# A change to a kernel

A Trainium2 kernel in raw Bass. Each change is traced through the code before it is run; then its result is given, and at the end why.

## The inputs

From the reference program:

~~~python
kernel_name = 'mk_recurrent_d1_jaxref_r4_57a778'
~~~

The reference program's inputs, by name, type and shape:

~~~text
L0_attn_x: float32 [16, 512, 256]
L0_attn_ln0_w: float32 [256]
L0_attn_ln0_b: float32 [256]
L0_attn_ln1_w: float32 [256]
L0_attn_ln1_b: float32 [256]
L0_attn_ln2_w: float32 [256]
L0_attn_ln2_b: float32 [256]
L0_attn_time_decay: float32 [256]
L0_attn_time_first: float32 [256]
L0_attn_tmk: float32 [256]
L0_attn_tmv: float32 [256]
L0_attn_tmr: float32 [256]
L0_attn_Wk: float32 [256, 256]
L0_attn_Wv: float32 [256, 256]
L0_attn_Wr: float32 [256, 256]
L0_attn_Wo: float32 [256, 256]
L0_attn_cmk: float32 [256]
L0_attn_cmr: float32 [256]
L0_attn_Wfk: float32 [1024, 256]
L0_attn_Wfr: float32 [256, 256]
L0_attn_Wfv: float32 [256, 1024]
L0_ffn_Wg: float32 [256, 8]
L0_ffn_W1: float32 [8, 256, 512]
L0_ffn_W2: float32 [8, 512, 256]
~~~

## The kernel

This version passes the check below. Parts that the changes do not touch are left out, as marked.

~~~python
from contextlib import ExitStack
import concourse.bass as bass
from concourse import mybir
F32 = mybir.dt.float32
I32 = mybir.dt.int32
ALU = mybir.AluOpType
ACT = mybir.ActivationFunctionType
AX_X = mybir.AxisListType.X
ds = bass.ds
P = 128
ROUTER_ROUNDS = 3
BIT_ROUND = 4
SELECT_ROUND = BIT_ROUND + 7
LIST_ROUND = SELECT_ROUND + 1
RING = 6
R_PEXP, R_COUNTS, R_SEL, R_ONEHOT, R_KEPT, R_ALL = 9, 13, 18, 30, 31, 54
PARAMS = ["ln1_w", "ln1_b", "ln2_w", "ln2_b", "decay", "first", "tmk", "tmv", "tmr", "cmk", "cmr"]
class Steps:
# ... lines 19 to 21 left out
    def then(self, ins):
        ins.then_inc(self.sem, 1)
        self.k += 1
        return self.k
    def wait(self, k=None):
        self.eng.wait_ge(self.sem, self.run * self.per_run + (self.k if k is None else k))
        if not isinstance(self.run, int):
            self.eng.sem_inc(self.waited)
    def end(self):
        assert self.k == self.per_run, (self.k, self.per_run)
def rwkv_times_moe(nc, x, xT, vec, ln0_w, ln0_b, WkT, WvT, WrT, WoT, WfkT, WfrT, WfvT, Wg, W1, W2,
                   consts, tile_iota, token_ids, pad_rows, sorted_list, xs_rows, out):
    T, C = x.shape
    SEQ = 512
    NB = T // SEQ
    CH = C // P
    J = SEQ // P
    NTILE = T // P
    HID = WfkT.shape[1]
    HC = HID // P
    E, _, F = W1.shape
    FK = F // P
    CAP = max(1, T // E)
# ... lines 45 to 53 stand in the diff
        def sem(name):
            return ctx.enter_context(nc.semaphore(name))
        s_ring = sb("s_ring", [P, 4 * J * C])
        vecs = sb("vecs", [P, CH, len(PARAMS)])
        V = {n: i for i, n in enumerate(PARAMS)}
        wneg = sb("wneg", [P, CH])
        uneg = sb("uneg", [P, CH])
        w0_bc = sb("w0_bc", [P, C])
        b0_bc = sb("b0_bc", [P, C])
        cst = sb("cst", [P, 5, P])
        ident, esum, eprefix, prefix, ones = (cst[:, i, :] for i in range(5))
        stats0 = sb("stats0", [P, NTILE, 2])
        info = sb("info", [P, NTILE, 4])
        place = sb("place", [P, NTILE], I32)
        expert_at = sb("expert_at", [1, NT], I32)
        stats_cur = sb("stats_cur", [P, J, 2])
        place_cur = sb("place_cur", [P, LT], I32)
        info_cur = sb("info_cur", [P, LT, 4], I32)
        bnst = sb("bnst", [P, J, 6])
        bnst0 = sb("bnst0", [P, J, 6])
        mv0 = sb("mv0", [P, J, 2])
        mv1 = sb("mv1", [P, J, 2])
        mv2 = sb("mv2", [P, J, 2])
        cf1 = sb("cf1", [P, 2, J])
        cf2 = sb("cf2", [P, 2, J])
        lnw1 = sb("lnw1", [P, 2, J])
        lnw2 = sb("lnw2", [P, 2, J])
        minus_half = sb("minus_half", [P, NTILE])
        ARENA = 33800
        arena = sb("arena", [P, ARENA])
        at = [0]
        def part(n):
            at[0] += n
            assert at[0] <= ARENA
# ... lines 88 to 103 left out
        hn = part(J * C).rearrange("p (j c) -> p j c", j=J)
        x_in = part(J * C).rearrange("p (j c) -> p j c", j=J)
        mixB = part(2 * CH * SEQ).rearrange("p (m c t) -> p m c t", m=2, c=CH)
        kf2 = part(HC * SEQ).rearrange("p (h t) -> p h t", h=HC)
        sigf = part(J * C)
        wk, wv, wr, wo, wfr = (part(CH * C).rearrange("p (k n) -> p k n", k=CH) for _ in range(5))
        wfk = part(CH * HID).rearrange("p (k n) -> p k n", k=CH)
        wfv = part(HC * C).rearrange("p (k n) -> p k n", k=HC)
        DESK = 10240
        desk = sb("desk", [P, DESK])
# ... lines 114 to 116 left out
        NE = NTILE * E
        def routing(n=NE):
            nonlocal ra
            ra += n
            assert ra <= DESK
            return desk[:, ra - n:ra]
        logits, probs, work, pexp, selT, oneT, win, mask8 = (routing() for _ in range(8))
        small = routing(8 * NTILE)
        mvA = routing(2 * NTILE)
# ... lines 126 to 128 left out
        gate = routing(NTILE)
        reset = routing(NE)
        ids_sb = routing(NTILE).bitcast(I32)
# ... lines 132 to 137 left out
        def ring(n, depth):
            rc[0] += n * depth
            assert rc[0] <= moe_end
            return [arena[:, rc[0] - n * (d + 1):rc[0] - n * d] for d in range(depth)]
        rows = ring(2 * C, RING)
        xn_t = ring(C, 2)
        xnT = [a.rearrange("p (k t) -> p k t", k=CH) for a in ring(C, 2)]
        w1_t = [a.rearrange("p (k f) -> p k f", k=CH) for a in ring(CH * F, 2)]
        hT_t = [a.rearrange("p (f t) -> p f t", f=FK) for a in ring(F, 2)]
        th_t = ring(C, 2)
# ... lines 148 to 154 stand in the diff
        psR = ctx.enter_context(nc.psum_tensor("psR", [P, 512], F32))
        names = """waited params_in ident_in consts_in xa_in0 xa_in1 xta_in0 xta_in1 weights_in proj_w_in wg_in halved
        a_step a_stats logits_done logits_kept wg_mean wg_ready decay_exp pool_const columns_set
        var_ready pow_ready bit_step bit_counted bit_summed route_step route_pe route_exp_in route_exp_out
        probs_turned routed pads_out list_cur list_scattered list_in w1_in w2_in
        x_in x_out s_out fetched x0_ready scaled0 embedded moments_step ln1_stats cf1_ready hn1_ready tr1_done
# ... lines 161 to 169 stand in the diff
        def wait_run(eng, s, value):
            eng.wait_ge(s, value)
            if not isinstance(value, int):
                eng.sem_inc(S["waited"])
        xT_k = xT.rearrange("(k p) t -> p k t", p=P)
        xrows = x.rearrange("(n p) c -> p n c", p=P)
        xs_store = xs_rows.rearrange("(n p) c -> p n c", p=P)
        y_ps = [psM[:, 2, 0:C], psR[:, 0:C]]
        def steps(eng, step):
            for t in range(-3, RING):
                step(t, t % RING, t // RING)
            with eng.Fori(1, NT // RING - 1) as g:
                for i in range(RING):
                    step(RING * g + i, i, g)
            for t in range(NT - RING, NT):
                step(t, t % RING, t // RING)
        block = ctx.enter_context(nc.Block())
        @block.sync
        def _(sp):
            def load_tokens(n):
                if n >= 2:
                    sp.wait_ge(S["a_stats"], n - 1)
                sp.dma_start(xa[n % 2], xrows[:, n * J:(n + 1) * J, :]).then_inc(S[f"xa_in{n % 2}"], 16)
            def load_channels(n):
                if n >= 2:
                    sp.wait_ge(S["logits_done"], n - 1)
                sp.dma_start(xta[n % 2], xT_k[:, :, n * SEQ:(n + 1) * SEQ]).then_inc(S[f"xta_in{n % 2}"], 16)
            def load_weights(ready, *pairs):
                for w_sb, w_dram in pairs:
                    sp.dma_start(w_sb, w_dram.rearrange("(k p) n -> p k n", p=P)).then_inc(S[ready], 16)
            load_tokens(0)
            load_tokens(1)
            sp.dma_start(x_in, xrows[:, 0:J, :]).then_inc(S["x_in"], 16)
            sp.dma_start(vecs[:], vec.rearrange("(c p) n -> p c n", p=P)).then_inc(S["params_in"], 16)
            sp.dma_start(w0_bc[:], ln0_w.partition_broadcast(P)).then_inc(S["params_in"], 16)
            sp.dma_start(b0_bc[:], ln0_b.partition_broadcast(P)).then_inc(S["params_in"], 16)
            load_tokens(2)
            load_tokens(3)
            sp.dma_start(cst[:], consts[:, 0:5 * P].rearrange("p (i q) -> p i q", i=5)).then_inc(S["ident_in"], 16)
            load_weights("proj_w_in", (wk, WkT), (wv, WvT), (wr, WrT))
            sp.dma_start(wg_sb.rearrange("p (k e) -> p k e", k=CH),
# ... lines 211 to 214 left out
            sp.dma_start(erev, consts[:, 5 * P:5 * P + E]).then_inc(S["consts_in"], 16)
            sp.dma_start(iota_sb[0:1, :], tile_iota).then_inc(S["consts_in"], 16)
            sp.dma_start(ids_sb, token_ids).then_inc(S["consts_in"], 16)
            sp.dma_start(sorted_list, pad_rows).then_inc(S["pads_out"], 16)
            def load_x(b):
                sp.dma_start(x_in, xrows[:, ds(b * J, J), :]).then_inc(S["x_in"], 16)
                store_x(b)
            def store_x(b):
                wait_run(sp, S["x_in"], b * 16 + 16)
                sp.dma_start(xs_store[:, ds(b * J, J), 0:C], x_in).then_inc(S["x_out"], 16)
            def x_free(b):
                wait_run(sp, S["x0_ready"], b)
                wait_run(sp, S["x_out"], b * 16)
            def store_s(b):
                wait_run(sp, S["s_done"], b + 1)
                sp.dma_start(xs_store[:, ds(b * J, J), C:2 * C],
                             tile_row(b).rearrange("p (j c) -> p j c", j=J)).then_inc(S["s_out"], 16)
            store_x(0)
            for b in range(ROUTER_ROUNDS):
# ... lines 234 to 242 left out
            store_s(0)
            with sp.Fori(4, NB) as b:
                x_free(b)
                wait_run(sp, S["s_out"], (b - 3) * 16)
                load_x(b)
                store_s(b - 3)
            sp.wait_ge(S["routed"], 1)
            for e in range(E):
# ... lines 251 to 265 stand in the diff
            pool.memset(minus_half[:], -0.5).then_inc(S["pool_const"], 1)
            pool.wait_ge(S["pool_const"], 1)
            mv = mvA.rearrange("p (n s) -> p n s", s=2)
            sv = small.rearrange("p (k n) -> p k n", n=NTILE)
            def norm_scales(g):
                st = Steps(pool, S["pow_ready"], 8, g, S["waited"])
                n = slice(g * 4 * J, (g + 1) * 4 * J)
                mean, var, half = mv[:, n, 0], mv[:, n, 1], minus_half[:, n]
                scale0, offset0, r, offset = stats0[:, n, 0], stats0[:, n, 1], info[:, n, 2], info[:, n, 3]
# ... lines 275 to 277 left out
                st.then(pool.tensor_tensor(r, sv[:, 0, n], half, ALU.pow))
# ... lines 279 to 282 left out
                st.then(pool.tensor_tensor(sv[:, 3, n], sv[:, 1, n], r, ALU.mult))
                st.wait()
                st.then(pool.tensor_scalar(sv[:, 4, n], sv[:, 3, n], EPS, 1.0, ALU.add, ALU.mult))
                st.wait()
                st.then(pool.tensor_tensor(sv[:, 5, n], sv[:, 4, n], half, ALU.pow))
                st.wait()
                st.then(pool.tensor_tensor(scale0, sv[:, 5, n], r, ALU.mult))
                st.wait()
# ... lines 291 to 302 stand in the diff
                st = Steps(pool, S[step], 2, b, S["waited"])
                wait_run(pool, S[stats], b + 1)
                pool.tensor_scalar(lnw[:, 0], mv[:, :, 1], EPS, 1.0, ALU.add, ALU.mult)
                st.then(pool.tensor_scalar(lnw[:, 1], mv[:, :, 0], -1.0, 0.0, ALU.mult, ALU.add))
                st.wait()
                st.then(pool.tensor_tensor(cf[:, 0], lnw[:, 0], minus_half[:, 0:J], ALU.pow))
                st.wait()
                pool.tensor_tensor(cf[:, 1], lnw[:, 1], cf[:, 0], ALU.mult).then_inc(S[ready], 1)
                st.end()
            def embed(b):
# ... lines 313 to 315 left out
                over_j = lambda a: a[:].rearrange("p (o c) -> p o c", o=1).to_broadcast([P, J, C])
# ... lines 317 to 331 left out
            def residual2(b):
                wait_run(pool, S["s_mult"], b + 1)
                xs = tile_row(b)
                pool.tensor_tensor(xs, xs, sigf, ALU.add).then_inc(S["s_done"], 1)
            def rstd1(b):
                rstd(b, "ln1_stats", mv1, lnw1, cf1, "rstd1_step", "cf1_ready")
            def rstd2(b):
                rstd(b, "ln2_stats", mv2, lnw2, cf2, "rstd2_step", "cf2_ready")
# ... lines 340 to 353 stand in the diff
            mix_r1(0)
            for b in range(ROUTER_ROUNDS):
                round_(b, b > 0)
                norm_scales(b + 1)
            with pool.Fori(ROUTER_ROUNDS, LIST_ROUND) as b:
                round_(b)
            round_(LIST_ROUND, listing=True)
# ... lines 361 to 376 stand in the diff
            pool.wait_ge(S["mixr2_done"], NB)
            for i in range(RING):
# ... lines 379 to 388 stand in the diff
                    gather(RING * g + (RING + i), i)
            for i in range(RING):
                scatter(NT - RING + i, i)
            for i in range(RING):
                pool.wait_ge(S[f"rows_out{i}"], 16 * (NT // RING))
        @block.scalar
        def _(act):
            act.wait_ge(S["params_in"], 48)
            act.activation(wneg[:], vecs[:, :, V["decay"]], ACT.Exp).then_inc(S["decay_exp"], 1)
            def norm0(b):
# ... lines 399 to 402 left out
                for j in range(J):
                    ins = act.activation(hn[:, j], x_in[:, j], ACT.Identity,
                                         scale=stats_cur[:, j, 0:1], bias=stats_cur[:, j, 1:2])
                ins.then_inc(S["x0_ready"], 1)
            def norm(b, cf, cf_ready, ready):
                wait_run(act, S[cf_ready], b + 1)
                xs = tile_row(b)
                for j in range(J):
                    ins = act.activation(hn[:, j], xs[:, j * C:(j + 1) * C], ACT.Identity,
                                         scale=cf[:, 0, j:j + 1], bias=cf[:, 1, j:j + 1])
                ins.then_inc(S[ready], 1)
            def affine(b, tr_done, w, bias, ready):
                wait_run(act, S[tr_done], b + 1)
                for c in range(CH):
                    act.activation(hT[:, c, 1:SEQ + 1], psT[:, c, :], ACT.Identity,
                                   scale=vecs[:, c, V[w]:V[w] + 1], bias=vecs[:, c, V[bias]:V[bias] + 1]
# ... lines 419 to 434 left out
            def take_kvr(b, lo, hi):
                if lo == 0 and not (isinstance(b, int) and b == 0):
                    wait_run(act, S["att_done"], 2 * b)
                for u in range(lo, hi):
                    act.wait_ge(S["proj_done"], b * (3 * CH) + (u + 1))
                    dst, src = kvs[:, u // CH, u % CH, :], psM[:, u % 3, :]
                    if u // CH == 2:
                        act.activation(dst, src, ACT.Tanh, scale=0.5).then_inc(S["kvr_ready"], 1)
                    else:
                        act.activation(dst, src, ACT.Copy).then_inc(S["kvr_ready"], 1)
            def exps(b, c):
# ... lines 446 to 450 left out
                act.activation(E2[c], E2[c], ACT.Exp, scale=-1.0).then_inc(S["exp_done"], 1)
            def relu(b, h):
                if h == 0:
                    wait_run(act, S["tr2_done"], b + 1)
                act.wait_ge(S["kf_done"], b * HC + (h + 1))
                act.activation(kf2[:, h], psM[:, h % 3, :], ACT.Relu).then_inc(S["relu_done"], 1)
            def square(b, h):
                act.wait_ge(S["relu_done"], b * HC + (h + 1))
                act.activation(kf2[:, h], kf2[:, h], ACT.Square).then_inc(S["sq_done"], 1)
            def sigmoid_fr(b):
                if not (isinstance(b, int) and b == 0):
                    wait_run(act, S["s_done"], b)
                for u in range(2):
                    act.wait_ge(S["fr_done"], 2 * b + (u + 1))
                    act.activation(sigf[:, u * 512:(u + 1) * 512], psM[:, (HC + u) % 3, :],
                                   ACT.Tanh, scale=0.5).then_inc(S["sigf_done"], 1)
# ... lines 467 to 471 left out
            def round_(b, ffn, ahead, softmax=False):
                if ahead:
                    norm0(b + 1)
                exps(b, 0)
                if ffn:
                    relus(b - 1, 0, 2)
                exps(b, 1)
                if softmax:
                    act.wait_ge(S["route_exp_in"], 1)
                    act.activation(probs, logits, ACT.Exp).then_inc(S["route_exp_out"], 1)
                if ffn:
                    relus(b - 1, 2, HC)
                    square(b - 1, HC - 1)
                if ahead:
                    norm1(b + 1)
                if ffn:
                    sigmoid_fr(b - 1)
                if ahead:
                    affine1(b + 1)
                    take_kvr(b + 1, 0, 2)
                norm2(b)
                if ahead:
                    take_kvr(b + 1, 2, 4)
                affine2(b)
                if ahead:
                    take_kvr(b + 1, 4, 6)
# ... lines 498 to 501 left out
            round_(0, False, True)
            with act.Fori(1, ROUTER_ROUNDS) as b:
                round_(b, True, True)
            round_(ROUTER_ROUNDS, True, True, softmax=True)
            with act.Fori(BIT_ROUND, NB - 1) as b:
                round_(b, True, True)
            round_(NB - 1, True, False)
            relus(NB - 1, 0, HC)
            square(NB - 1, HC - 1)
            sigmoid_fr(NB - 1)
            def xn(t, i, g):
                act.wait_ge(S[f"gathered{i}"], g * 16 + 16)
# ... lines 514 to 520 stand in the diff
                if not (isinstance(t, int) and t < 2):
                    wait_run(act, S["y_done"], t - 1)
                act.wait_ge(S["h_done"], t + 1)
                act.activation(hT_t[i % 2].rearrange("p f t -> p (f t)"), psM[:, i % 2, :], ACT.Gelu
                               ).then_inc(S["gelu_done"], 1)
            def tanh(t, i):
# ... lines 527 to 533 stand in the diff
                    xn(t + 3, (i + 3) % RING, g + (i + 3) // RING)
                if not isinstance(t, int) or -1 <= t < NT - 1:
                    gelu(t + 1, (i + 1) % RING)
                if not isinstance(t, int) or t >= 0:
                    tanh(t, i)
            steps(act, step)
        @block.tensor
        def _(pe):
# ... lines 542 to 556 left out
            def router_point(b, point):
                router(b * 4 + (4 + point), point, b * 2 + (2 + point // 2))
            def sum_bit(b, point):
                pe.wait_ge(S["bit_counted"], (b - BIT_ROUND) * 4 + (point + 3))
                pe.matmul(psR[:, 0:1], esum, tiny[:, 4:5], start=True, stop=True).then_inc(S["bit_summed"], 1)
            def softmax(b, point):
                if point == 1:
# ... lines 564 to 567 left out
                elif point >= 2:
                    sum_bit(b, point)
            def route(b, point):
                pe.wait_ge(S["route_step"], (R_COUNTS, R_SEL, R_ONEHOT, R_KEPT)[point])
                if point == 0:
                    pe.matmul(psR[:, 0:1], esum, tiny[:, 5:6], start=True, stop=True)
                    ins = pe.matmul(psR[:, 1:2], eprefix, tiny[:, 6:7], start=True, stop=True)
                elif point == 1:
                    for j in range(J):
                        ins = pe.transpose(psR[:, j * P:(j + 1) * P], oneT[:, j * P:(j + 1) * P], ident)
                elif point == 2:
# ... lines 579 to 582 left out
            nothing = lambda b, point: None
# ... lines 584 to 596 left out
            def project(b, *ms):
                for m in ms:
# ... lines 599 to 603 left out
                    for c in range(CH):
# ... lines 605 to 607 left out
                        elif not (isinstance(b, int) and b == 0):
                            if u == 0:
                                wait_run(pe, S["kvr_ready"], b * (3 * CH))
                                if not (isinstance(b, int) and b == 1):
                                    wait_run(pe, S["sigf_done"], 2 * b - 2)
# ... lines 613 to 618 left out
            def project_out(b):
                wait_run(pe, S["att_done"], CH * b + CH)
                if not (isinstance(b, int) and b == 0):
                    wait_run(pe, S["relu_done"], HC * b)
                    wait_run(pe, S["sigf_done"], 2 * b - 1)
                for j in range(J):
                    for c in range(CH):
                        ins = pe.matmul(psM[:, 1 + j // 2, (j % 2) * C:(j % 2 + 1) * C],
                                        att[:, c, j * P:(j + 1) * P], wo[:, c, :], start=(c == 0), stop=(c == CH - 1))
                ins.then_inc(S["o_done"], 1)
            def hidden(b, extra, rnd):
                wait_run(pe, S["mix2_done"], b + 1)
                for h in range(HC):
                    if h < 3:
                        if isinstance(b, int) and b == NB - 1:
                            pe.wait_ge(S["x2_done"], NB)
                            pe.wait_ge(S["sigf_done"], 2 * NB - 2)
                        else:
                            wait_run(pe, S["kvr_ready"], b * (3 * CH) + (3 * CH + 4 + h))
                    else:
                        pe.wait_ge(S["relu_done"], b * HC + (h - 2))
# ... lines 640 to 643 left out
                    if h == 5:
                        extra(rnd, 0)
            def receptance(b):
                wait_run(pe, S["mixr2_done"], b + 1)
                for u in range(2):
                    pe.wait_ge(S["relu_done"], b * HC + (HC + u - 2))
                    for j in (2 * u, 2 * u + 1):
                        for k in range(CH):
                            ins = pe.matmul(psM[:, (HC + u) % 3, (j % 2) * C:(j % 2 + 1) * C],
# ... lines 653 to 655 left out
            def channel_out(b, j):
                if j == 0:
                    pe.wait_ge(S["sq_done"], b * HC + HC)
                    wait_run(pe, S["mix2_done"], b + 1)
                for h in range(HC):
                    ins = pe.matmul(psKV[:, j // 2, (j % 2) * C:(j % 2 + 1) * C], kf2[:, h, j * P:(j + 1) * P],
                                    wfv[:, h, :], start=(h == 0), stop=(h == HC - 1))
                ins.then_inc(S["kv_done"], 1)
            def round_(b, extra, ffn=True, ahead=True):
                if ffn:
                    hidden(b - 1, extra, b)
                    receptance(b - 1)
                    extra(b, 1)
                    channel_out(b - 1, 0)
                    channel_out(b - 1, 1)
                else:
                    extra(b, 0)
                    extra(b, 1)
                if ahead:
                    turn1(b + 1)
                if ffn:
                    channel_out(b - 1, 2)
                project_out(b)
                if ffn:
                    channel_out(b - 1, 3)
                if ahead:
                    project(b + 1, 0)
                extra(b, 2)
                if ahead:
                    project(b + 1, 1)
                turn2(b)
                if ahead:
                    project(b + 1, 2)
                extra(b, 3)
# ... lines 690 to 697 left out
            round_(0, router_point, ffn=False)
            with pe.Fori(1, ROUTER_ROUNDS) as b:
                round_(b, router_point)
            round_(ROUTER_ROUNDS, softmax)
            with pe.Fori(BIT_ROUND, SELECT_ROUND) as b:
                round_(b, sum_bit)
            round_(SELECT_ROUND, route)
            with pe.Fori(LIST_ROUND, NB - 1) as b:
                round_(b, nothing)
            round_(NB - 1, nothing, ahead=False)
            hidden(NB - 1, nothing, NB)
# ... lines 709 to 711 left out
            def turn_x(t, i):
                wait_run(pe, S["xn_done"], t + 1)
                if not (isinstance(t, int) and t < 2):
                    wait_run(pe, S["mlp_in_ready"], t - 1)
                for k in range(CH):
                    ins = pe.transpose(psT[:, i % 2, k * P:(k + 1) * P], xn_t[i % 2][:, k * P:(k + 1) * P], ident)
                ins.then_inc(S["turned"], 1)
            def mlp_in(t, i):
                wait_run(pe, S["mlp_in_ready"], t + 1)
                if not (isinstance(t, int) and t < 2):
                    wait_run(pe, S["gelu_done"], t - 1)
# ... lines 723 to 726 left out
                ins.then_inc(S["h_done"], 1)
            def mlp_out(t, i):
                src = expert_at[0:1, t:t + 1] if isinstance(t, int) else expert_at[0:1, ds(t, 1)]
                w = pe.value_load(src, min_val=0, max_val=(E - 1) * FK * C)
                wait_run(pe, S["gelu_done"], t + 1)
                if not (isinstance(t, int) and t < 2):
                    wait_run(pe, S["combined"], t - 1)
                for f in range(FK):
                    ins = pe.matmul(y_ps[i % 2], hT_t[i % 2][:, f, :], w2_sb[:, ds(w + f * C, C)],
                                    start=(f == 0), stop=(f == FK - 1))
                ins.then_inc(S["y_done"], 1)
            def step(t, i, g):
                if not isinstance(t, int) or -2 <= t < NT - 2:
                    turn_x(t + 2, (i + 2) % RING)
                if not isinstance(t, int) or -1 <= t < NT - 1:
                    mlp_in(t + 1, (i + 1) % RING)
# ... lines 743 to 748 stand in the diff
            v.memset(hT[:, :, 0:1], 0.0)
            v.memset(pp[:, 0:1], -1e38)
            v.memset(aa[:, 0:1], 0.0)
            v.memset(bb[:, 0:1], 0.0).then_inc(S["columns_set"], 1)
            v.wait_ge(S["columns_set"], 1)
            def prepare():
                v.wait_ge(S["decay_exp"], 1)
                v.tensor_scalar(wneg[:], wneg[:], -1.0, None, ALU.mult)
# ... lines 757 to 762 left out
            def router_weights():
                v.wait_ge(S["wg_mean"], 1)
                for k in range(CH):
                    ins = v.scalar_tensor_tensor(wgc[:, k * E:(k + 1) * E], psR[:, 0:E], -1.0 / C,
                                                 wg_sb[:, k * E:(k + 1) * E], ALU.mult, ALU.add)
                ins.then_inc(S["wg_ready"], 1)
            def statistics(b, i, g):
# ... lines 770 to 779 left out
                st.then(v.tensor_copy(mvA[:, ds(b * (2 * J), 2 * J)], mv0[:].rearrange("p j s -> p (j s)")))
                st.wait()
                st.end()
            def keep_logits(n, q):
                wait_run(v, S["logits_done"], n + 4)
                v.tensor_copy(logits[:, ds(n * (J * E), J * E)], psR[:, q * J * E:(q + 1) * J * E]
                              ).then_inc(S["logits_kept"], 1)
            def router_point(b, point):
                statistics(b * 4 + (4 + point), point % 2, b * 2 + (2 + point // 2))
                keep_logits(b * 4 + point, point)
# ... lines 790 to 792 left out
            over_e = lambda a: a.rearrange("p (t o) -> p t o", o=1).to_broadcast([P, NTILE, E])
            sm = lambda k: small[:, k * NTILE:(k + 1) * NTILE]
            def scores():
# ... lines 796 to 799 left out
                v.tensor_copy(info[:, :, 0:1].rearrange("p t o -> p (t o)").bitcast(I32), ids_sb)
# ... lines 801 to 804 left out
                R.then(v.tensor_tensor(te(logits), te(logits), info[:, :, 2:3].to_broadcast([P, NTILE, E]), ALU.mult))
# ... lines 806 to 809 left out
            def probabilities():
# ... lines 811 to 819 left out
                assert R.k == R_PEXP, R.k
# ... lines 821 to 825 left out
            def try_bit(b, point):
                bits = 2 + point
                st = Steps(v, S["bit_step"], 3 * 4, b - BIT_ROUND, S["waited"])
                st.k = 3 * bits
                if isinstance(b, int) and b == ROUTER_ROUNDS and point == 2:
                    st.then(v.memset(t_f, 0.0))
                    st.then(v.memset(bit.bitcast(I32), 1 << 29))
                else:
                    wait_run(v, S["bit_summed"], (b - BIT_ROUND) * 4 + bits)
                    v.tensor_scalar(bit.bitcast(I32), bit.bitcast(I32), 1, None, ALU.logical_shift_right)
# ... lines 836 to 839 left out
                st.then(v.tensor_tensor(cand.bitcast(I32), t_f.bitcast(I32), bit.bitcast(I32), ALU.bitwise_or))
                st.wait()
                v.tensor_scalar(work, selT, cand, None, ALU.is_ge, ALU.add, accum_out=cnt).then_inc(S["bit_counted"], 1)
            def softmax(b, point):
                if point < 3:
                    (scores, probabilities, turned_probabilities)[point]()
                if point >= 2:
                    try_bit(b, point)
# ... lines 848 to 855 stand in the diff
                R.then(v.scalar_tensor_tensor(kept, psR[:, 0:1], float(CAP), cand, ALU.is_ge, ALU.mult))
                R.wait()
                R.then(v.tensor_tensor(t_f, t_f, kept, ALU.max))
                R.wait()
                v.tensor_scalar(oneT, selT, t_f, None, ALU.is_gt, ALU.add, accum_out=tiny[:, 5:6])
                R.then(v.tensor_scalar(work, selT, t_f, None, ALU.is_equal, ALU.add, accum_out=tiny[:, 6:7]))
                R.wait()
                assert R.k == R_COUNTS, R.k
                R.then(v.tensor_tensor_scan(win, ones[:, 0:1].to_broadcast([P, SEQ]), work, 0.0, ALU.mult, ALU.add))
            def select():
# ... lines 866 to 873 left out
                assert R.k == R_SEL, R.k
            def choose():
# ... lines 876 to 894 left out
                R.then(v.tensor_tensor(te(work), te(work),
                                       erev.rearrange("p (o e) -> p o e", o=1).to_broadcast([P, NTILE, E]), ALU.mult))
# ... lines 897 to 900 left out
                assert R.k == R_ONEHOT, R.k
            def keep_prefix():
                v.wait_ge(S["route_pe"], 3)
                R.then(v.tensor_copy(win, psR[:]))
                assert R.k == R_KEPT, R.k
            def place_tokens():
# ... lines 907 to 912 left out
                R.then(v.tensor_scalar(c8(0).bitcast(I32), et(work)[:, :, NTILE - 1], float(P - 1), None, ALU.add))
                R.wait()
                R.then(v.tensor_scalar(c8(1).bitcast(I32), c8(0).bitcast(I32), 7, None, ALU.logical_shift_right))
                R.wait()
                R.then(v.tensor_copy(c8(2), c8(1).bitcast(I32)))
# ... lines 918 to 925 left out
                R.then(v.tensor_tensor(et(work), et(work), c8(5).rearrange("p (e o) -> p e o", o=1).to_broadcast([P, E, NTILE]),
# ... lines 927 to 934 left out
                R.then(v.tensor_copy(place[:], sm(6)))
                R.wait()
                R.then(v.tensor_scalar(sm(2).bitcast(I32), place[:], P - 1, None, ALU.bitwise_and))
                R.then(v.tensor_scalar(sm(3).bitcast(I32), place[:], 7, None, ALU.logical_shift_right))
                R.wait()
                R.then(v.tensor_copy(sm(4), sm(2).bitcast(I32)))
                R.then(v.tensor_copy(sm(5), sm(3).bitcast(I32)))
                R.wait()
                R.then(v.scalar_tensor_tensor(place[:], sm(4), float(NT), sm(5), ALU.mult, ALU.add))
                R.then(v.tensor_scalar(info[:, :, 1:2].rearrange("p t o -> p (t o)"), gate, 0.5, None, ALU.mult))
                tw3 = tw[0:1, :].rearrange("p (n e) -> p n e", e=E)
                R.then(v.tensor_tensor(tw3, iota_sb[0:1, :].rearrange("p (n o) -> p n o", o=1).to_broadcast([1, NT, E]),
                                       c8(3)[0:1, :].rearrange("p (o e) -> p o e", o=1).to_broadcast([1, NT, E]), ALU.is_ge))
                R.wait()
                R.then(v.tensor_reduce(win[0:1, 0:NT], tw3, AX_X, ALU.add))
                R.wait()
                R.then(v.tensor_scalar(expert_at[:], win[0:1, 0:NT], float(E - 1), float(CH * F), ALU.min, ALU.mult))
# ... lines 952 to 967 stand in the diff
                v.tensor_copy(stats_cur[:].rearrange("p j s -> p (j s)"),
                              stats0[:].rearrange("p t s -> p (t s)")[:, ds(b * (2 * J), 2 * J)]
                              ).then_inc(S["fetched"], 1)
            def moments(b, mv, st, ready):
                xs = tile_row(b)
                for j in range(J):
                    ins = v.bn_stats(bnst[:, j], xs[:, j * C:(j + 1) * C])
# ... lines 975 to 1041 left out
            def wkv(b, extra, ahead):
# ... lines 1043 to 1045 left out
                for c in range(CH):
                    if c == 0 and not (isinstance(b, int) and b == 0):
                        wait_run(v, S["o_done"], b)
                    extra(b, c)
                    if c == 1 and ahead:
# ... lines 1051 to 1055 left out
                v.wait_ge(S["o_done"], b + 1)
                xs = tile_row(b)
                v.tensor_tensor(xs, xs, psM[:, 1:3, :].rearrange("p b n -> p (b n)"), ALU.add).then_inc(S["x2_done"], 1)
                wait_run(v, S["x2_done"], b + 1)
                moments(b, mv2, st, "ln2_stats")
                st.end()
            def residual2(b):
                v.wait_ge(S["kv_done"], J * b + J)
# ... lines 1064 to 1070 stand in the diff
                if ahead:
                    mix1(b + 1)
                residual1(b)
                extra(b, 2)
                if ffn:
# ... lines 1076 to 1083 stand in the diff
            fetch(0)
            moments1(0)
            mix1(0)
            prepare()
            router_weights()
            round_(0, router_point, ffn=False)
            with v.Fori(1, ROUTER_ROUNDS) as b:
                round_(b, router_point)
            v.wait_ge(S["pow_ready"], 16)
            round_(ROUTER_ROUNDS, softmax)
# ... lines 1094 to 1113 stand in the diff
                if not (isinstance(t, int) and t < 2):
                    wait_run(v, S["h_done"], t - 1)
                v.tensor_copy(w1_t[i % 2].rearrange("p k f -> p (k f)"), w1_sb[:, ds(w, CH * F)])
                v.wait_ge(S["turned"], t + 1)
                v.tensor_copy(xnT[i % 2].rearrange("p k t -> p (k t)"), psT[:, i % 2, 0:C]
                              ).then_inc(S["mlp_in_ready"], 1)
            def combine(t, i, g):
# ... lines 1121 to 1127 stand in the diff
                st.wait()
                v.tensor_tensor(out_t[i], th, rows[i][:, 0:C], ALU.add).then_inc(S["combined"], 1)
                st.end()
            def step(t, i, g):
                if not isinstance(t, int) or t < NT - 3:
                    take_info(t + 3, (i + 3) % RING, g + (i + 3) // RING)
                if not isinstance(t, int) or -2 <= t < NT - 2:
                    mlp_input(t + 2, (i + 2) % RING)
                if not isinstance(t, int) or t >= 0:
                    if not (isinstance(t, int) and t < RING):
                        wait_run(v, S[f"rows_out{i}"], g * 16)
                    combine(t, i, g)
                    if not isinstance(t, int) or t < NT - RING:
                        take_index(t + RING, i)
# ... lines 1142 to 1147 stand in the diff
    import numpy as np
    import concourse.bacc as bacc
    from concourse.bass_utils import run_bass_kernel_spmd
    a = {k: np.asarray(v) for k, v in inputs.items()}
    x = np.ascontiguousarray(a["L0_attn_x"]).reshape(-1, a["L0_attn_x"].shape[-1])
    T, C = x.shape
    E = a["L0_ffn_Wg"].shape[1]
    names = dict(ln1_w="ln1_w", ln1_b="ln1_b", ln2_w="ln2_w", ln2_b="ln2_b", decay="time_decay",
# ... lines 1156 to 1158 left out
    consts = np.concatenate([
        p[:, None] == p[None, :], same, same & (p[:, None] < p[None, :]), p[:, None] <= p[None, :],
        np.ones((P, P)), np.broadcast_to(E - np.arange(E), (P, E))], axis=1).astype(np.float32)
    NT = T // P + E
    arrays = {
        "x": x,
        "xT": np.ascontiguousarray(x.T),
        "vec": np.stack([a["L0_attn_" + names[n]] for n in PARAMS], axis=1),
        "ln0_w": a["L0_attn_ln0_w"],
        "ln0_b": a["L0_attn_ln0_b"],
        **{n + "T": np.ascontiguousarray(a["L0_attn_" + n].T) for n in ("Wk", "Wv", "Wr", "Wo", "Wfk", "Wfr", "Wfv")},
# ... lines 1170 to 1174 left out
        "token_ids": np.arange(T, dtype=np.int32).reshape(T // P, P).T,
        "pad_rows": np.stack([T + np.arange(NT * P), *np.zeros((3, NT * P))], axis=1).astype(np.int32),
# ... lines 1177 to 1180 left out
    args.append(nc.dram_tensor("sorted_list", (NT * P, 4), I32, kind="Internal").ap())
    args.append(nc.dram_tensor("xs_rows", (T, 2 * C), F32, kind="Internal").ap())
    args.append(nc.dram_tensor("out_0_dram", (T, C), F32, kind="ExternalOutput").ap())
# ... lines 1184 to 1186 left out
~~~

## The check

Each version is built for the chip and then run in the instruction-level simulator with its race detector on. The run must end, and the outputs must be finite and agree with the reference within bounds. A version can fail by a data race, a semaphore race, a deadlock, NaN or inf, wrong values, a read of memory that it has not written, or a refusal by the build. The simulator fills memory that was never written with NaN and refuses most reads of bytes that still belong to an earlier tile.

## Change 1, to the kernel above

~~~diff
--- before.py
+++ after.py
@@ -45,9 +45,9 @@
     EPS = 1e-5
     NT = sorted_list.shape[0] // P
     NCH = NTILE // J
-    LT = -(-NTILE // (NB - LIST_ROUND + 1))
+    LT = NTILE // (NB - LIST_ROUND)
     assert CH == 2 and J == 4 and E * NCH == P and NT >= NTILE + E - 1 and NT % RING == 0
-    assert NB == 4 * (ROUTER_ROUNDS + 1) and BIT_ROUND == ROUTER_ROUNDS + 1
+    assert NB == 4 * (ROUTER_ROUNDS + 1) and BIT_ROUND == ROUTER_ROUNDS + 1 and NTILE % LT == 0
     with ExitStack() as ctx:
         def sb(name, shape, dt=F32):
             return ctx.enter_context(nc.sbuf_tensor(name, shape, dt))
@@ -148,7 +148,9 @@
         out_t = ring(C, RING)
         list_sb = sb("list_sb", [P, NT, 4], I32)
         row_idx = [sb(f"row_idx{i}", [P, 1], I32) for i in range(RING)]
-        info_t = [sb(f"info_t{i}", [P, 4], I32) for i in range(RING)]
+        s_idx = sb("s_idx", [P, RING], I32)
+        out_idx = [sb(f"out_idx{i}", [P, 1], I32) for i in range(RING)]
+        info_t = [sb(f"info_t{i}", [P, 4]) for i in range(RING)]
         psT = ctx.enter_context(nc.psum_tensor("psT", [P, 2, 512], F32))
         psM = ctx.enter_context(nc.psum_tensor("psM", [P, 3, 512], F32))
         psKV = ctx.enter_context(nc.psum_tensor("psKV", [P, 2, 512], F32))
@@ -161,9 +163,9 @@
         h1_ready mix1_step mix1_done mixr_scaled mixr1_done proj_done kvr_ready wkv_step pre_done relu2_done exp_done att_done o_done
         x2_done ln2_step ln2_stats cf2_ready hn2_ready tr2_done h2_ready mix2_step mix2_done mixr2_done
         kf_done relu_done sq_done fr_done sigf_done kv_done s_done s_mult rstd1_step rstd2_step
-        rows_zeroed idx_ready info_ready xn_done turned mlp_in_ready h_done gelu_done y_done tanh_done
+        rows_zeroed idx_ready s_idx_ready info_ready xn_done turned mlp_in_ready h_done gelu_done y_done tanh_done
         combine_step combined""".split()
-        names += [f"gathered{i}" for i in range(RING)] + [f"rows_out{i}" for i in range(RING)]
+        names += [f"{n}{i}" for n in ("gathered", "s_gathered") for i in range(RING)] + [f"rows_out{i}" for i in range(RING)]
         S = {n: sem(n) for n in names}
         def tile_row(b):
             return s_ring[:, ds((b & 3) * (J * C), J * C)]
@@ -251,15 +253,15 @@
                 sp.dma_start(w2_sb.rearrange("p (e k f) -> p e k f", e=E, k=FK)[:, e],
                              W2[e].rearrange("(k p) f -> p k f", p=P)).then_inc(S["w2_in"], 16)
             store_s(NB - 3)
+            sp.wait_ge(S["list_scattered"], 16 * NTILE)
+            sp.dma_start(list_sb[:].rearrange("p n w -> p (n w)"),
+                         sorted_list.rearrange("(p n) w -> p (n w)", p=P)).then_inc(S["list_in"], 16)
             sp.wait_ge(S["mix2_done"], NB)
             sp.wait_ge(S["mixr2_done"], NB)
             for e in range(E):
                 sp.dma_start(w1_sb.rearrange("p (e k f) -> p e k f", e=E, k=CH)[:, e],
                              W1[e].rearrange("(k p) f -> p k f", p=P)).then_inc(S["w1_in"], 16)
             store_s(NB - 2)
-            sp.wait_ge(S["list_scattered"], 16 * NTILE)
-            sp.dma_start(list_sb[:].rearrange("p n w -> p (n w)"),
-                         sorted_list.rearrange("(p n) w -> p (n w)", p=P)).then_inc(S["list_in"], 16)
             store_s(NB - 1)
         @block.gpsimd
         def _(pool):
@@ -291,12 +293,11 @@
                 pool.tensor_tensor(offset0, sv[:, 2, n], scale0, ALU.mult)
                 st.then(pool.tensor_tensor(offset, sv[:, 2, n], r, ALU.mult))
                 st.end()
-            def add_to_list(b):
-                n = b - LIST_ROUND + 1
-                wait_run(pool, S["list_cur"], n)
+            def add_to_list(b, half):
+                wait_run(pool, S["list_cur"], b - (LIST_ROUND - 1))
                 if isinstance(b, int) and b == LIST_ROUND:
                     pool.wait_ge(S["pads_out"], 16)
-                for j in range(NTILE - (n - 1) * LT if b is NB else LT):
+                for j in range(half * LT // 2, (half + 1) * LT // 2):
                     pool.indirect_dma_start(sorted_list[:, :], bass.IndirectOffsetOnAxis(place_cur[:, j:j + 1], axis=0),
                                             info_cur[:, j, :], None).then_inc(S["list_scattered"], 16)
             def rstd(b, stats, mv, lnw, cf, step, ready):
@@ -340,14 +341,18 @@
             def round_(b, ffn=True, listing=False, ahead=True):
                 if ahead:
                     embed(b + 1)
+                if listing:
+                    add_to_list(b, 0)
+                if ahead:
                     rstd1(b + 1)
+                if listing:
+                    add_to_list(b, 1)
+                if ahead:
                     mix_r1(b + 1)
                 rstd2(b)
                 if ffn:
                     residual2(b - 1)
                 mix_r2(b)
-                if listing:
-                    add_to_list(b)
             norm_scales(0)
             embed(0)
             rstd1(0)
@@ -361,16 +366,19 @@
             with pool.Fori(LIST_ROUND + 1, NB - 1) as b:
                 round_(b, listing=True)
             round_(NB - 1, listing=True, ahead=False)
-            add_to_list(NB)
-            residual2(NB - 1)
-            def gather(t, i):
+            def gather(t, i, columns=slice(0, 2 * C), source=xs_rows[:, :]):
                 wait_run(pool, S["idx_ready"], t + 1)
-                pool.indirect_dma_start(rows[i], None, xs_rows[:, :],
+                pool.indirect_dma_start(rows[i][:, columns], None, source,
                                         bass.IndirectOffsetOnAxis(row_idx[i][:, 0:1], axis=0),
                                         bounds_check=T - 1, oob_is_err=False).then_inc(S[f"gathered{i}"], 16)
+            def gather_s(t):
+                pool.wait_ge(S["s_idx_ready"], 1)
+                pool.indirect_dma_start(rows[t][:, C:2 * C], None, xs_rows.rearrange("t (h c) -> (t h) c", h=2),
+                                        bass.IndirectOffsetOnAxis(s_idx[:, t:t + 1], axis=0),
+                                        bounds_check=2 * T - 1, oob_is_err=False).then_inc(S[f"s_gathered{t}"], 16)
             def scatter(t, i):
                 wait_run(pool, S["combined"], t + 1)
-                pool.indirect_dma_start(out[:, :], bass.IndirectOffsetOnAxis(info_t[i][:, 0:1], axis=0),
+                pool.indirect_dma_start(out[:, :], bass.IndirectOffsetOnAxis(out_idx[i][:, 0:1], axis=0),
                                         out_t[i], None, bounds_check=T - 1, oob_is_err=False
                                         ).then_inc(S[f"rows_out{i}"], 16)
             pool.wait_ge(S["mix2_done"], NB)
@@ -379,10 +387,13 @@
                 ins = pool.memset(rows[i], 0.0)
             ins.then_inc(S["rows_zeroed"], 1)
             pool.wait_ge(S["rows_zeroed"], 1)
+            for t in range(RING):
+                gather(t, t, slice(0, C), x[:, :])
+            residual2(NB - 1)
             pool.wait_ge(S["x_out"], 16 * NB)
             pool.wait_ge(S["s_out"], 16 * NB)
             for t in range(RING):
-                gather(t, t)
+                gather_s(t)
             with pool.Fori(0, NT // RING - 1) as g:
                 for i in range(RING):
                     scatter(RING * g + i, i)
@@ -514,7 +525,7 @@
                 wait_run(act, S["info_ready"], t + 1)
                 if not (isinstance(t, int) and t < 2):
                     wait_run(act, S["turned"], t - 1)
-                nf = info_t[i][:].bitcast(F32)
+                nf = info_t[i]
                 act.activation(xn_t[i % 2], rows[i][:, 0:C], ACT.Identity, scale=nf[:, 2:3], bias=nf[:, 3:4]
                                ).then_inc(S["xn_done"], 1)
             def gelu(t, i):
@@ -527,7 +538,7 @@
                 if not (isinstance(t, int) and t < 2):
                     wait_run(act, S["combined"], t - 1)
                 wait_run(act, S["y_done"], t + 1)
-                act.activation(th_t[i % 2], y_ps[i % 2], ACT.Tanh, scale=info_t[i][:, 1:2].bitcast(F32)
+                act.activation(th_t[i % 2], y_ps[i % 2], ACT.Tanh, scale=info_t[i][:, 1:2]
                                ).then_inc(S["tanh_done"], 1)
             def step(t, i, g):
                 if not isinstance(t, int) or -3 <= t < NT - 3:
@@ -743,6 +754,8 @@
                 if not isinstance(t, int) or t >= 0:
                     mlp_out(t, i)
             pe.wait_ge(S["w2_in"], 16 * E)
+            pe.wait_ge(S["relu_done"], HC * NB)
+            pe.wait_ge(S["sigf_done"], 2 * NB)
             steps(pe, step)
         @block.vector
         def _(v):
@@ -848,8 +861,9 @@
             def route(b, point):
                 if b == SELECT_ROUND:
                     (count_ties, select, choose, keep_prefix)[point]()
-                elif b == LIST_ROUND and point == 0:
+                elif point == 0:
                     place_tokens()
+                    list_part(b)
             def count_ties():
                 v.wait_ge(S["bit_summed"], 30)
                 v.wait_ge(S["bit_counted"], 30)
@@ -952,16 +966,17 @@
                 R.wait()
                 v.tensor_copy(tiny[:, 60:61], tiny[:, 0:1]).then_inc(S["routed"], 1)
                 R.end()
-            nothing = lambda b, point: None
             def list_part(b):
                 n = b - LIST_ROUND
                 if not (isinstance(b, int) and b == LIST_ROUND):
                     wait_run(v, S["list_scattered"], n * (16 * LT))
-                size = NTILE - n * LT if b is NB else LT
-                v.tensor_copy(place_cur[:, 0:size], place[:, ds(n * LT, size)])
-                v.tensor_copy(info_cur[:].rearrange("p t w -> p (t w)")[:, 0:4 * size],
-                              info[:].rearrange("p t w -> p (t w)")[:, ds(n * (4 * LT), 4 * size)].bitcast(I32)
+                v.tensor_copy(place_cur[:], place[:, ds(n * LT, LT)])
+                v.tensor_copy(info_cur[:].rearrange("p t w -> p (t w)"),
+                              info[:].rearrange("p t w -> p (t w)")[:, ds(n * (4 * LT), 4 * LT)].bitcast(I32)
                               ).then_inc(S["list_cur"], 1)
+            def listing(b, point):
+                if point == 0:
+                    list_part(b)
             def fetch(b):
                 if not (isinstance(b, int) and b == 0):
                     wait_run(v, S["x0_ready"], b)
@@ -1064,7 +1079,7 @@
                 v.wait_ge(S["sigf_done"], 2 * b + 2)
                 v.scalar_tensor_tensor(sigf, sigf, 1.0, psKV[:].rearrange("p b n -> p (b n)"), ALU.add, ALU.mult
                                        ).then_inc(S["s_mult"], 1)
-            def round_(b, extra, ffn=True, ahead=True, listing=False):
+            def round_(b, extra, ffn=True, ahead=True):
                 if ahead:
                     fetch(b + 1)
                 wkv(b, extra, ahead)
@@ -1076,8 +1091,6 @@
                     residual2(b - 1)
                 extra(b, 3)
                 mix2(b)
-                if listing:
-                    list_part(b)
             for n in range(4):
                 statistics(n, n % 2, n // 2)
             v.wait_ge(S["pow_ready"], 8)
@@ -1094,20 +1107,17 @@
             with v.Fori(BIT_ROUND, SELECT_ROUND) as b:
                 round_(b, try_bit)
             round_(SELECT_ROUND, route)
-            round_(LIST_ROUND, route, listing=True)
+            round_(LIST_ROUND, route)
             with v.Fori(LIST_ROUND + 1, NB - 1) as b:
-                round_(b, nothing, listing=True)
-            round_(NB - 1, nothing, ahead=False, listing=True)
-            list_part(NB)
-            residual2(NB - 1)
+                round_(b, listing)
+            round_(NB - 1, listing, ahead=False)
+            def index_of(t):
+                return list_sb[:, t, 0:1] if isinstance(t, int) else list_sb[:, ds(t, 1), 0:1].rearrange("p n w -> p (n w)")
             def take_index(t, i):
-                src = list_sb[:, t, 0:1] if isinstance(t, int) else list_sb[:, ds(t, 1), 0:1].rearrange("p n w -> p (n w)")
-                v.tensor_copy(row_idx[i][:], src).then_inc(S["idx_ready"], 1)
+                v.tensor_copy(row_idx[i][:], index_of(t)).then_inc(S["idx_ready"], 1)
             def take_info(t, i, g):
-                if not (isinstance(t, int) and t < RING):
-                    wait_run(v, S[f"rows_out{i}"], g * 16)
                 src = list_sb[:, t, :] if isinstance(t, int) else list_sb[:, ds(t, 1), :].rearrange("p n w -> p (n w)")
-                v.tensor_copy(info_t[i][:], src).then_inc(S["info_ready"], 1)
+                v.tensor_copy(info_t[i][:], src.bitcast(F32)).then_inc(S["info_ready"], 1)
             def mlp_input(t, i):
                 src = expert_at[0:1, t:t + 1] if isinstance(t, int) else expert_at[0:1, ds(t, 1)]
                 w = v.value_load(src, min_val=0, max_val=(E - 1) * CH * F)
@@ -1121,7 +1131,10 @@
                 st = Steps(v, S["combine_step"], 2, t, S["waited"])
                 th = th_t[i % 2]
                 wait_run(v, S["tanh_done"], t + 1)
-                st.then(v.scalar_tensor_tensor(out_t[i], y_ps[i % 2], info_t[i][:, 1:2].bitcast(F32),
+                if isinstance(t, int) and t < RING:
+                    v.wait_ge(S[f"s_gathered{i}"], 16)
+                v.tensor_copy(out_idx[i][:], index_of(t))
+                st.then(v.scalar_tensor_tensor(out_t[i], y_ps[i % 2], info_t[i][:, 1:2],
                                                rows[i][:, C:2 * C], ALU.mult, ALU.mult))
                 st.wait()
                 st.then(v.scalar_tensor_tensor(th, th, 1.0, out_t[i], ALU.add, ALU.mult))
@@ -1142,6 +1155,8 @@
             v.wait_ge(S["list_in"], 16)
             for t in range(RING):
                 take_index(t, t)
+            v.tensor_scalar(s_idx[:], list_sb[:, 0:RING, 0], 2.0, 1.0, ALU.mult, ALU.add).then_inc(S["s_idx_ready"], 1)
+            residual2(NB - 1)
             v.wait_ge(S["w1_in"], 16 * E)
             steps(v, step)
 def kernel(**inputs):
~~~

### Trace

1. The diff, in order.
 - `LT` goes from 13 to 16, with T=8192, NB=16, NTILE=64, LIST_ROUND=12 and NT=72; `place_cur` and `info_cur` grow.
 - New `s_idx` and six `out_idx`; `info_t` becomes F32.
 - New semaphores `s_idx_ready` and `s_gathered0..5`.
 - SP: the `list_in` load moves ahead of the W1 loads.
 - Pool: `add_to_list` is cut into halves that move earlier in the round. The first six gathers split into an x part before `residual2(NB-1)` and an s part after `s_out`. `scatter` uses `out_idx`.
 - Act: bitcasts are dropped.
 - PE: waits on `relu_done` and `sigf_done` are added before `steps`.
 - Vector: `list_part` moves to point 0; `residual2(NB-1)` moves after `take_index`; `take_info` loses its `rows_out` wait; `combine` gains an `s_gathered` wait and the `out_idx` copy.

2. Sizes follow from the asserts. `E * NCH == P` with NCH=16 gives E=8, and NT = 64 + 8 = 72, a multiple of 6. `LT = 64 // 4 = 16` and 64 % 16 = 0. Rounds 12, 13, 14 and 15 copy tiles 0-15, 16-31, 32-47 and 48-63, so dropping the fifth piece `list_part(NB)` loses nothing. The halves are j 0-7 and 8-15. SBUF growth is about a hundred bytes before padding.

3. Do the list counts agree? `list_part(b)` raises `list_cur` once per round. `add_to_list` waits for `b - (LIST_ROUND - 1)`: 1 at b=12, 2 at 13, 4 at 15. Each round raises `list_scattered` by 16*16 = 256, and `list_part` waits for `n * (16 * LT)`: 256 at b=13, 768 at b=15. That is every scatter of the previous rounds, so `place_cur` is not overwritten under a DMA. SP waits for 1024, the total. The first half at b=12 waits `pads_out`, ahead of every scatter.

4. Are `place` and `info` complete when `list_part(12)` runs directly after `place_tokens`? The write of `place` and the `gate` write to info column 1 are both `R.then`, and later `R.wait()` lines cover them before `routed`. Columns 2 and 3 come from Pool's `norm_scales`, which ends in round 2; the vector side's wait for `scores` lies partly in omitted lines that the diff leaves alone.

5. Can Pool, now blocked earlier, deadlock? In round b Pool runs `embed(b+1)`, then waits for `list_cur`. Vector reaches it at `extra(b, 0)` after `fetch(b+1)` and `wait_run(v, S["o_done"], b)`. That `o_done` is `project_out(b-1)`, in PE round b-1, which uses Pool results of rounds up to b-1. Vector's `list_part(b)` needs only Pool's scatters of round b-1. `rstd1(b+1)` comes between the halves and waits for `ln1_stats`, made by `moments1(b+1)`; the printed skeleton places work for b+1 at c == 1, after point 0. `embed(b+1)` has already run on Pool by then. No cycle appears.

6. The end of the kernel, in wait order. SP issues `list_in` after `store_s(13)` (`s_done` 14, from Pool round 14) and 1024 scatter counts, all from round 15 or before. Vector finishes round 15, waits `list_in`, makes six indices and `s_idx`, then runs `residual2(15)`. Pool waits `mix2_done` and `mixr2_done` at 16, zeroes `rows`, gathers x using `idx_ready` 1 to 6, then waits `s_mult` in `residual2(15)`. `s_done` 16 releases `store_s(15)`, then `s_out` 256, then `gather_s`. Vector's `w1_in` wait follows its own `residual2`, and SP's W1 loads stand behind the `list_in` load and the waits for `mix2_done` and `mixr2_done`. No wait points backwards.

7. Is the early x gather the right data? `store_x` copies `x_in`, loaded from `xrows`, to `xs_store[..., 0:C]`, so x itself holds the same row. It is an input, so no DRAM write needs ordering. The pads have index T or more and are skipped by `bounds_check=T - 1`; their zeros come from the memset behind `rows_zeroed`.

8. `gather_s` views `xs_rows` as `(t h) c`; row 2*idx+1 is the s half. The largest pad is 8192 + 9215 = 17407, giving 34815, exact below 2^24 as the Trainium skill states for VectorE integers converted through FP32. A pad gives at least 2T+1, above `2 * T - 1`, hence is skipped. `s_idx` is written once, and Pool waits `s_idx_ready` before use. The offset operand `s_idx[:, t:t + 1]` has the form of `place_cur[:, j:j + 1]`.

9. Rows 0-5 now have two semaphores. Act's `xn` waits `gathered` 16 and reads only columns 0:C. `combine` for t < 6 waits `s_gathered` 16 and reads C:2C. At t=6 the full gather raises `gathered0` to 32, and `xn` waits g*16+16 = 32. That gather waits `idx_ready` 7, from `take_index(6, 0)`, which follows `combine(0)`; so both parts landed and both reads are past.

10. Is `info_t` overwritten early without the `rows_out` wait? At step t `take_info(t+3)` uses the slot of tile t-3. Its readers are `xn(t-3)`, `tanh(t-3)` and vector's `combine(t-3)`, which ran in an earlier step and waited on `tanh_done`. Scatter no longer reads it. The former wait protected only that reader.

11. `out_idx[i]` is read by scatter t. Vector rewrites it at t+6 after `wait_run(v, S[f"rows_out{i}"], g * 16)`: at t=6 the value 16, one scatter done; at t=66, g=11, 176. The copy stands before the first `st.then` and `combined` rises on the third compute instruction after the copy, after `st.wait()`. The Trainium skill describes the Vector queue as strict FIFO, and the intervening waited instruction also follows the copy, so `combined` covers it. The copy takes no `st.then`, so `Steps(..., 2, ...)` still counts two.

12. Types: `src.bitcast(F32)` keeps 4-byte elements, and both sides F32 give a copy of columns 1-3. Column 0 becomes a tiny denormal that nobody reads, because the index is copied as I32 into `out_idx`. No NaN pattern arises from a small integer.

13. PSUM under earlier MoE steps: `mlp_in` writes psM banks 0 and 1 and `mlp_out` bank 2, which Act reads in `relu(15)` and `sigmoid_fr(15)`. PE waits for `HC * NB` and `2 * NB`, the exact final totals. `psKV`, read by vector's `residual2(15)`, is not written by the steps. psT was read by `affine2(15)`, before `xn` on Act, and `turn_x` waits `xn_done`.

14. Arena overlap is the open place. Rows are zeroed while PE may still read `mixB`, `kf2`, the weights, and Vector reads `sigf`. Ring bases and `moe_end` are in omitted lines. The rings need 3072+512+512+2048+1024+512+1536 = 9216 words (taking F=512 from the psM operand of `gelu`) and are held under `moe_end`, not `ARENA`. If `w1_sb` (8192) shares that region the need is 17408. With HC=8 the parts from `hn` on would total 15872, leaving 17928 before `hn` for it. Also, `w1_sb` is itself loaded behind `mix2_done` and `mixr2_done`, before the last `hidden` need have run. The printed evidence agrees with a region dead after those two counts, though it cannot prove it.

15. No certain fault is found. The riskiest new access is the zeroing and x gather of `rows` ahead of `residual2(NB-1)`, closed by `pool.wait_ge(S["mix2_done"], NB)` and the `mixr2_done` gate, provided the rings end before `x_in`, `mixB`, `kf2` and `sigf`. If not, a data race would come first. The forecast is a pass.

Verdict before the run: it passes the check (chance of passing: 85 in 100).

### Result

The version passed the check.

## Why change 1 passed

A near version failed with a semaphore race:

~~~text
SemaphoreRace: Pool (I-824) increments semaphore 196:gathered0 from 16 to 32 and is not ordered after Activation (I-1687)'s wait for it >= 16, which can be met by Pool (I-796) (incremented it to 16) and also by this update: on hardware the wait may pass after either.
~~~

From that version to this one:

~~~diff
--- before.py
+++ after.py
@@ -166,5 +166,5 @@
         rows_zeroed idx_ready s_idx_ready info_ready xn_done turned mlp_in_ready h_done gelu_done y_done tanh_done
         combine_step combined""".split()
-        names += [f"gathered{i}" for i in range(RING)] + [f"rows_out{i}" for i in range(RING)]
+        names += [f"{n}{i}" for n in ("gathered", "s_gathered") for i in range(RING)] + [f"rows_out{i}" for i in range(RING)]
         S = {n: sem(n) for n in names}
         def tile_row(b):
@@ -376,5 +376,5 @@
                 pool.indirect_dma_start(rows[t][:, C:2 * C], None, xs_rows.rearrange("t (h c) -> (t h) c", h=2),
                                         bass.IndirectOffsetOnAxis(s_idx[:, t:t + 1], axis=0),
-                                        bounds_check=2 * T - 1, oob_is_err=False).then_inc(S[f"gathered{t}"], 16)
+                                        bounds_check=2 * T - 1, oob_is_err=False).then_inc(S[f"s_gathered{t}"], 16)
             def scatter(t, i):
                 wait_run(pool, S["combined"], t + 1)
@@ -522,5 +522,5 @@
             sigmoid_fr(NB - 1)
             def xn(t, i, g):
-                act.wait_ge(S[f"gathered{i}"], 16 if isinstance(t, int) and t < RING else g * 16 + 32)
+                act.wait_ge(S[f"gathered{i}"], g * 16 + 16)
                 wait_run(act, S["info_ready"], t + 1)
                 if not (isinstance(t, int) and t < 2):
@@ -1133,5 +1133,5 @@
                 wait_run(v, S["tanh_done"], t + 1)
                 if isinstance(t, int) and t < RING:
-                    v.wait_ge(S[f"gathered{i}"], 32)
+                    v.wait_ge(S[f"s_gathered{i}"], 16)
                 v.tensor_copy(out_idx[i][:], index_of(t))
                 st.then(v.scalar_tensor_tensor(out_t[i], y_ps[i % 2], info_t[i][:, 1:2],
~~~

The easiest break is the split of the first six gathers. `gather(t, t, slice(0, C), x[:, :])` and `gather_s(t)` both fill `rows[t]`, and between them stand only waits that do not involve Act's `xn`.

In the passing version the x half counts on `gathered{t}` and the s half on `s_gathered{t}`. `xn` waits `g * 16 + 16` on the first, and `combine` waits 16 on the second. `gathered0` next rises, 16 to 32, at the gather of tile 6. That gather waits `idx_ready` 7, which `take_index(6, 0)` raises after `combine(0)`, itself downstream of `xn(0)`.

The near version put both halves on `gathered{t}`. The message shows Pool I-824 raising `gathered0` from 16 to 32, unordered after Act I-1687's wait for 16; I-824 is likely `gather_s(0)` and I-796 the x gather. The rule behind the message: an increment that could also meet a wait must be ordered after that wait, or after the increments that the wait counted. The DMA page gives the chip's reason: two DMAs in flight on one semaphore can fill each other's count before the first has landed. That harm was not run.

The trace in hindsight. Step 9 decided the case: it separates the two semaphores, gives the wait values 16 and 16, and orders the next increment through `idx_ready` 7 behind `combine(0)`. Step 15 ranked another access riskiest, the early use of `rows`; the near version broke at the semaphore instead.

Steps 4 and 14 rest partly on left-out lines: the vector side's waits in `scores`, and the ring bases with `moe_end`. Step 14 also assumes HC=8. The pass settles both doubts for the simulator, which reported no race on `info` or `rows`; the arena layout itself stays unprinted, and nothing about the chip follows from the pass.

To carry over. When one DMA into a buffer is split into two with different consumers, and one of them waits for the first half alone, check that each half has its own semaphore, or that the second increment is ordered after the wait on the first or after the first increment.
